# A change to a kernel

A Trainium2 kernel in raw Bass. Each change is traced through the code before it is run; then its result is given, and at the end why.

## The inputs

From the reference program:

~~~python
kernel_name = 'mk_conv_seq_d1_conv_nhwc192_r2_188ace'
~~~

The reference program's inputs, by name, type and shape:

~~~text
x: float32 [8, 64, 64, 96]
L0_conv_u_w: float32 [288, 96]
L0_conv_u_b: float32 [288]
L0_conv_v_w: float32 [288, 96]
L0_conv_v_b: float32 [288]
L0_conv_o_w: float32 [96, 288]
L0_conv_o_b: float32 [96]
L0_conv_rpe1_pos_w: float32 [256, 1]
L0_conv_rpe1_pos_b: float32 [256]
L0_conv_rpe1_lw: float32 [3, 256, 256]
L0_conv_rpe1_lb: float32 [3, 256]
L0_conv_rpe1_out_w: float32 [288, 256]
L0_conv_rpe1_out_b: float32 [288]
L0_conv_rpe2_pos_w: float32 [256, 1]
L0_conv_rpe2_pos_b: float32 [256]
L0_conv_rpe2_lw: float32 [3, 256, 256]
L0_conv_rpe2_lb: float32 [3, 256]
L0_conv_rpe2_out_w: float32 [288, 256]
L0_conv_rpe2_out_b: float32 [288]
~~~

## The kernel

This version passes the check below. Parts that the changes do not touch are left out, as marked.

~~~python
import itertools
import concourse.bass as bass
from concourse import mybir
from contextlib import ExitStack
IMAGES, HEIGHT, WIDTH, E = 8, 64, 64, 96
D = 288
RPE, LAYERS = 256, 3
EPS = 1e-8
P = 128
H = P // 2
NB = 4
STEPS = HEIGHT // 2
# ... lines 13 to 15 left out
NCH = 3
KW = (P, P, D - 2 * P)
REST = 3 * KW[2]
UNIT = 8
UNITS = D // UNIT
RC = RPE // P
TOK = NB * P
CH = 4
CHUNKS = STEPS // CH
# ... lines 25 to 28 left out
def tno_kernel(nc, x, x_eT, u_wT, u_b, v_wT, v_b, o_wT, o_b, pos_w, pos_b, lwT, lb, out_wT, out_b, out):
    f32, f32r, i32 = mybir.dt.float32, mybir.dt.float32r, mybir.dt.int32
    ALU, ACT, AX = mybir.AluOpType, mybir.ActivationFunctionType, mybir.AxisListType
    ctx = ExitStack()
    with ctx:
        base = -(-nc.sbuf_base // 32) * 32
        def place(name, shape, offset, dtype=f32):
            return nc.alloc_sbuf_tensor_at(name, shape, dtype, offset=base + offset)
        V_BYTES = STEPS * D * NB * 4
        v = place("v", [P, D // 2, STEPS * NB, 2], 0)
        free_rows = place("free_rows", [P, D // 2, 2, P], 0)
        def rows(first, count, width=P, partitions=slice(0, P)):
            return free_rows[partitions, first:first + count, 1, 0:width]
        CHUNK_ROWS = CH * NB
        FREE_CHUNKS = CHUNKS // 2
# ... lines 44 to 55 left out
        V = V_BYTES
        U_BYTES = D * NB * 4
        u_in = place("u_in", [P, CH, NB, D], V)
        x_e = place("x_e", [E, 2, TOK], V + 18432)
        x_e1 = place("x_e1", [E, CH, TOK], V + 18432)
        XHL = [22528, 32768]
        xh = [place(f"xh{k}", [KE, TOK], V + XHL[k], f32r) for k in range(2)]
        xl = [place(f"xl{k}", [KE, TOK], V + XHL[k] + 2048, f32r) for k in range(2)]
        xa = [place(f"xa{k}", [P, NB, E], V + (26624, 49152)[k]) for k in range(2)]
        u_out = place("u_out", [P, NB, D], V + 28160)
        g = place("g", [P, 5, TOK], V + 36864, f32r)
        g1 = [place(f"g1{k}", [P, 5, TOK], V + 26624 + 12288 * k, f32r) for k in range(2)]
        x_late = [place(f"x_late{k}", [P, CHUNK_ROWS, E], V + offset) for k, offset in enumerate((0, 13824, 36864))]
        def x_chunk(c):
            if c < FREE_CHUNKS:
                return rows(CHUNK_ROWS * c, CHUNK_ROWS, E)
            if c == FREE_CHUNKS:
                return free_rows[:, X_FREE:X_FREE + CHUNK_ROWS, 1, P - E:P]
            return x_late[c - FREE_CHUNKS - 1][:]
        x_n = place("x_n", [P, CH * NB, E], V + 22528)
        stage_place = [place(f"stage{k}", [P, 2, H, UNIT], V + U_BYTES * k) for k in range(CH)]
# ... lines 77 to 85 stand in the diff
        r_ones = place("r_ones", [P, P], V + 54528)
        r_posi = place("r_posi", [P, P], V + 55040, i32)
        wo_raw = place("wo_raw", [P, NCH, E], V + 20608)
        r_pw = place("r_pw", [P, 2, 2, RC], V + 20480)
        r_lb = place("r_lb", [P, 2, LAYERS, RC], V + 20512)
        K = V + 55552
        wv = place("wv", [KE, 2, D], K, f32r)
        wu = place("wu", [KE, 2, D], K + 2304, f32r)
        wo = place("wo", [P, 5, E], K + 4608, f32r)
        minus = place("minus", [P, 1], K + 6528)
        ident = place("ident", [P, P], K + 6560)
        swap = place("swap", [P, P], K + 7072)
        rn = place("rn", [P, ALL_STEPS * NB], K + 7584)
        n_tmp = place("n_tmp", [P, 3, CH * NB + 2], K + 8608)
# ... lines 100 to 103 left out
        X_BANK, O_BANK, Y_BANK = 6, 7, 4
# ... lines 105 to 109 left out
        u_dram = nc.dram_tensor("u_dram", (HALVES, STEPS, P, D * NB), f32, kind="Internal").ap()
        a_dram = nc.dram_tensor("a_dram", (2, UNITS, P, UNIT), f32, kind="Internal").ap()
        def sem(name):
            return ctx.enter_context(nc.semaphore(name))
        x_first_loaded, x_all_loaded = sem("x_first_loaded"), sem("x_all_loaded")
# ... lines 115 to 120 stand in the diff
        rpe_spread, rpe_normed, rpe_layer = sem("rpe_spread"), sem("rpe_normed"), sem("rpe_layer")
        a_ready, a_stored = sem("a_ready"), sem("a_stored")
        xn_loaded, squared, norms_summed, norms_ready = (
            sem("xn_loaded"), sem("squared"), sem("norms_summed"), sem("norms_ready"))
        xa_loaded = [sem(f"xa_loaded{k}") for k in range(2)]
        x_scaled, x_transposed, xh_ready, xl_ready = (
            sem("x_scaled"), sem("x_transposed"), sem("xh_ready"), sem("xl_ready"))
        projected, silu_done = sem("projected"), sem("silu_done")
        rows_set, g_rows_set = sem("rows_set"), sem("g_rows_set")
        ua_stored = [sem(f"ua_stored{k}") for k in range(2)]
        ub_stored = sem("ub_stored")
        u_loaded = [sem(f"u_loaded{k}") for k in range(CH)]
        ug_part, ug_ready, y_transposed = sem("ug_part"), sem("ug_ready"), sem("y_transposed")
        gh_ready, gl_ready = sem("gh_ready"), sem("gl_ready")
        o_projected, o_ready = sem("o_projected"), sem("o_ready")
        xe_loaded = [[sem(f"xe_loaded{h}{k}") for k in range((2, CH)[h])] for h in range(2)]
        o_stored = [[sem(f"o_stored{h}{k}") for k in range((2, CH)[h])] for h in range(2)]
        stage_loaded = [sem(f"stage_loaded{k}") for k in range(STAGES)]
        toepA_ready, toepB_ready = sem("toepA_ready"), sem("toepB_ready")
        vt_transposed, vt_ready = sem("vt_transposed"), sem("vt_ready")
        toep_zeroed = sem("toep_zeroed")
        columns_done, conv_done = sem("columns_done"), sem("conv_done")
# ... lines 143 to 149 stand in the diff
        def wait(engine, semaphore, count):
            if isinstance(count, int) and count <= 0:
                return
            engine.wait_ge(semaphore, count)
        def chunks(engine, body, alone=1, after=None, tail=2):
# ... lines 155 to 158 left out
            with engine.Fori(alone, CHUNKS - tail) as c:
                body(c, False, False)
            for c in range(CHUNKS - tail, CHUNKS):
                body(c, False, c == CHUNKS - 1)
        Y_PARTS, TILES = 3, 4
        def conv_through(engine, half, unit):
            before = half * (Y_PARTS * (UNITS - 1) + 1)
            if unit < UNITS - 1:
# ... lines 167 to 172 left out
        def _(sp):
            def rows_of(half, step, steps, i):
                j, first = step // (STEPS // 2), STEPS * half + 2 * (step % (STEPS // 2))
                return x[first:first + 2 * steps].rearrange("s (q c) (j i e) -> j i c (s q) e", q=2, j=2, i=2)[j, i]
            def tokens_of(array, half, step):
                j, first = step // (STEPS // 2), STEPS * half + 2 * (step % (STEPS // 2))
# ... lines 179 to 184 stand in the diff
                for i in range(2):
                    sp.dma_start(x_chunk(0)[H * i:H * i + H, NB * first:NB * (first + steps)],
                                 rows_of(0, first, steps, i)).then_inc(loaded, 16)
            for n, (weight, bias) in enumerate(((v_wT, v_b), (u_wT, u_b))):
                for array, partitions in ((weight, slice(0, E)), (bias, slice(E, KE))):
                    sp.dma_start(rows(W_RAW + NCH * n, NCH, E, partitions), array.rearrange("p (h q) -> p h q", h=NCH)
# ... lines 191 to 193 left out
            for n in range(2):
                for o in range(RC):
                    sp.dma_start(rows(lw_row(n, o, 0, 0), LAYERS * RC),
                                 lwT[n].rearrange("l (c p) (o q) -> o p (l c) q", p=P, q=P)[o]).then_inc(rpe_loaded, 16)
                for c in range(RC):
                    sp.dma_start(rows(OW + NCH * (RC * n + c), NCH, E),
                                 out_wT[n, P * c:P * c + P].rearrange("p (h q) -> p h q", h=NCH)).then_inc(rpe_loaded, 16)
                sp.dma_start(rows(OB + NCH * n, NCH, E, slice(0, 1)),
                             out_b[n:n + 1, :].rearrange("p (h q) -> p h q", h=NCH)).then_inc(rpe_loaded, 16)
# ... lines 203 to 208 left out
            def store_a(part):
                sp.wait_ge(a_ready, 2)
                units = slice(A_UNITS * part, A_UNITS * (part + 1))
                for n in range(2):
                    sp.dma_start(a_dram[n, units].rearrange("u k c -> k u c"),
                                 r_a[:, n].rearrange("p (u c) -> p u c", c=UNIT)[:, units]).then_inc(a_stored, 16)
            def load_norms(j):
                sp.wait_ge(norms_summed, 1 + CHUNKS + j)
                for i in range(2):
                    sp.dma_start(x_n[H * i:H * i + H], rows_of(1, CH * j, CH, i)).then_inc(xn_loaded, 16)
# ... lines 219 to 224 left out
            def store_u(half, t, source, stored):
                sp.wait_ge(silu_done, PAIRS * (STEPS * half + t) + PAIRS)
                sp.dma_start(u_dram[half, bass.ds(t, 1)].rearrange("s p m -> p (s m)"),
                             source.rearrange("p n c -> p (n c)")).then_inc(stored, 16)
# ... lines 229 to 237 left out
            def load_stage(half, n):
                k = n % STAGES
                if n >= STAGES:
                    sp.wait_ge(toepA_ready, UNITS * half + n - STAGES + 1)
                    sp.wait_ge(toepB_ready, 2 * (UNITS * half + n - STAGES + 1))
                src = a_dram[0, n]
                runs = bass.AP(src.tensor, src.offset, [[UNIT, H], [UNITS * P * UNIT, 2], [1, H * UNIT]])
                for i in range(2):
                    sp.dma_start(stage[half][k][H * i:H * i + H].rearrange("p a k c -> p a (k c)"), runs
                                 ).then_inc(stage_loaded[k], 16)
# ... lines 248 to 261 left out
            for c in range(CHUNKS):
                phase_a(c, c == 0, c == CHUNKS - 1)
            def phase_c(half):
                for n in range(STAGES, UNITS):
                    load_stage(half, n)
                    if half == 0 and n == NORMS_FROM + 1:
                        for k in range(2):
                            sp.wait_ge(ua_stored[k], 16 * (STEPS // 2))
# ... lines 270 to 272 left out
                    if half == 0 and n == UNITS - 2:
                        load_u(0, 2, 2)
                if half == 0:
                    sp.wait_ge(norms_summed, 1 + 2 * CHUNKS)
# ... lines 277 to 280 left out
                    load_u(1, 0, 0)
                for k in range(STAGES):
                    n = UNITS - STAGES + k
# ... lines 284 to 290 stand in the diff
                sp.wait_ge(x_transposed, STEPS + 1)
                load_xa(2, 2)
                def body(c, first, last):
                    for r in range(CH):
                        t = CH * c + r
                        if not (first and r == 0) and not (last and r > 0):
                            sp.wait_ge(y_transposed, NCH * t)
                            load_u(0, t + 3, r + 3)
# ... lines 299 to 313 stand in the diff
                for c in range(CHUNKS):
                    body(c, c == 0, c == CHUNKS - 1)
                store_out(0, STEPS - 1, STEPS - 1)
            def phase_b1():
                def body(c, first, last):
                    for r in range(CH):
                        t = CH * c + r
                        if not (first and r == 0) and not (last and r > 0):
                            sp.wait_ge(y_transposed, NCH * STEPS + NCH * t)
# ... lines 323 to 328 left out
                for c in range(CHUNKS):
                    body(c, c == 0, c == CHUNKS - 1)
# ... lines 331 to 341 left out
        def _(pool):
# ... lines 343 to 353 left out
            def scale(xs, source, r):
                factor = rn[:, bass.ds(xs * NB, NB)].unsqueeze(2).to_broadcast([P, NB, E])
                nc.gpsimd.tensor_tensor(out=xa[r % 2][:], in0=source, in1=factor, op=ALU.mult).then_inc(x_scaled, 1)
            def scale_a0(t, c, r):
                pool.wait_ge(norms_ready, 1 if isinstance(t, int) and t < FIRST else c + 2)
                wait(pool, x_transposed, t - 1)
                scale(t, x_chunk(c)[:, NB * r:NB * (r + 1)], r)
            def scale_a1(t, loads, chunk, r):
                pool.wait_ge(norms_ready, CHUNKS + chunk + 2)
                pool.wait_ge(xa_loaded[r % 2], 32 * loads)
                scale(STEPS + t, xa[r % 2][:], r)
            def square(source, target):
                nc.gpsimd.tensor_tensor(out=target, in0=source, in1=source, op=ALU.mult).then_inc(squared, 1)
            def square_a0(c, r):
                if r == 0:
                    pool.wait_ge(x_all_loaded, 32 * (c + 1))
                    pool.wait_ge(norms_summed, c + 1)
                square(x_chunk(c)[:, NB * r:NB * (r + 1)], x_sq[:, NB * r:NB * (r + 1)])
            def square_a1(j):
                pool.wait_ge(xn_loaded, 32 * (j + 1))
                square(x_n[:], x_n[:])
            def split_low(n, w):
                pool.wait_ge(w_split, n + 1)
                nc.gpsimd.tensor_tensor(out=w[:, 1].rearrange("p (h q) -> p h q", h=NCH),
                                        in0=rows(W_RAW + NCH * n, NCH, E, slice(0, KE)),
                                        in1=w[:, 0].rearrange("p (h q) -> p h q", h=NCH).bitcast(f32), op=ALU.subtract
                                        ).then_inc(w_lows, 1)
# ... lines 381 to 393 stand in the diff
                            square_a0(c + 2, k)
            for c in range(CHUNKS):
                phase_a(c, c == 0, c == CHUNKS - 1)
            def zero(tile, count):
                for k in range(2):
# ... lines 399 to 407 stand in the diff
                scale_a1(t, 1, 0, t)
            def gate(half, t, r, loads, start=0, end=D):
                pool.wait_ge(u_loaded[r % CH], 16 * CHUNKS * half + 16 * loads)
                tile = u_in[:, r % CH, :, start:end].rearrange("p n (c e) -> p n c e", e=2)
                return nc.gpsimd.tensor_tensor(
                    out=tile, in0=tile, in1=v[:, start // 2:end // 2, bass.ds(t * NB, NB)].rearrange("p c n e -> p n c e"),
                    op=ALU.mult)
            def open_b(half):
                conv_through(pool, half, EARLY // UNIT - 1)
                for t in range(1 + half):
                    gate(half, t, t, 1, 0, EARLY).then_inc(ug_part, 1)
                conv_through(pool, half, UNITS - 1)
# ... lines 420 to 423 left out
            def body0(c, first, last):
                for r in range(CH):
                    t = CH * c + r
                    if not (last and r == CH - 1):
                        gate(0, t + 1, r + 1, c + 1 + (r + 1) // CH).then_inc(ug_ready, 1)
                    if not (last and r >= CH - 2):
# ... lines 430 to 438 stand in the diff
                    if not (last and r == CH - 1) and not (first and r == 0):
                        gate(1, CH * c + (r + 1), r + 1, c + 1 + (r + 1) // CH).then_inc(ug_ready, 1)
            chunks(pool, body1)
        @block.scalar
        def _(act):
            act.dma_start(r_pw[:, 0], pos_w).then_inc(pos_loaded, 16)
            act.dma_start(r_pw[:, 1], pos_b).then_inc(pos_loaded, 16)
            def high_x(xs, r, bank=X_BANK):
                act.wait_ge(x_transposed, xs + 1)
                wait(act, projected, PAIRS * (xs - 1))
                nc.scalar.copy(xh[r % 2][0:E], ps[0:E, bank]).then_inc(xh_ready, 1)
            def silu(xs, pair, target, source):
                act.wait_ge(projected, PAIRS * xs + (pair + 1))
                nc.scalar.activation(target, source, ACT.Silu).then_inc(silu_done, 1)
# ... lines 453 to 455 left out
            def silu_v(half, t, pair):
                if half:
                    act.wait_ge(ug_ready, t + 1)
                silu(STEPS * half + t, pair, v[:, :, bass.ds(t * NB + 2 * pair, 2)],
# ... lines 460 to 463 left out
            def high_g(m, k, bank, tile, free):
                act.wait_ge(y_transposed, NCH * m + (k + 1))
                wait(act, o_projected, free)
                if k < 2:
                    nc.scalar.copy(tile[:, 2 * k], ps[:, bank]).then_inc(gh_ready, 1)
                else:
# ... lines 470 to 479 stand in the diff
                    t = CH * c + r
                    opening = first and r < FIRST
                    if not opening and not (last and r == CH - 1):
                        high_x(t + 1, r + 1)
                    for pair in range(2):
                        silu_v(0, t, pair)
                    if opening:
                        high_x(t + 1, r + 1)
                    for pair in range(2):
                        silu_u(0, t, pair, u_tile(0, r), ua_stored[r % 2], 16 * (2 * c + r // 2))
            for c in range(CHUNKS):
                phase_a(c, c == 0, c == CHUNKS - 1)
            def phase_c(half):
                def evacuate_vt(n):
                    N = UNITS * half + n
                    act.wait_ge(vt_transposed, N + 1)
                    wait(act, conv_done, N - 1)
                    nc.scalar.copy(vt[n % 2][:], ps[:, VT_BANK:VT_BANK + 2].rearrange("p b (c m) -> p (b c) m", m=P)
                                   ).then_inc(vt_ready, 1)
                def evacuate_y(n):
                    act.wait_ge(conv_done, UNITS * half + n + 1)
                    bank, pair, pairs = SET_BANK[n % 2], UNIT // 2 * n, UNIT // 4
                    nc.scalar.copy(v[:, pair:pair + pairs],
                                   ps[:, bank].rearrange("p (c e m) -> p c m e", e=2, m=P)).then_inc(conv_out, 1)
                    for i in range(2 if n < UNITS - 1 else 0):
                        to, of = slice(H * i, H * i + H), slice(H - H * i, P - H * i)
# ... lines 506 to 509 left out
                for n in range(UNITS):
                    if n:
                        evacuate_y(n - 1)
                    if n + 1 < UNITS:
                        evacuate_vt(n + 1)
                    elif half == 0:
                        high_x(STEPS, 0)
                evacuate_y(UNITS - 1)
            def body0(c, first, last):
                for r in range(CH):
                    t = CH * c + r
                    start = first and r == 0
                    if not start and not (last and r == CH - 1):
                        high_x(STEPS + t + 1, r + 1)
                    banks = [Y_BANK + (NCH * r + k) % 2 for k in range(NCH)]
# ... lines 525 to 530 stand in the diff
                        for pair in range(2):
                            silu_v(1, t, pair)
# ... lines 533 to 540 stand in the diff
                    for k in range(NCH):
                        high_g(STEPS + t, k, NCH * (r % 2) + k, g1[r % 2], 0 if first and r < 2 else STEPS + t - 1)
            phase_c(0)
            chunks(act, body0)
# ... lines 545 to 547 left out
        def _(dve):
            links = [0]
            def link(instruction):
                links[0] += 1
                instruction.then_inc(dve_chain, 1)
                dve.wait_ge(dve_chain, links[0])
            def inverse(total, root, inv):
                ts, stt = nc.vector.tensor_scalar, nc.vector.scalar_tensor_tensor
                steps = [lambda: ts(root.bitcast(i32), total.bitcast(i32), 1, None, ALU.logical_shift_right),
                         lambda: ts(root.bitcast(i32), root.bitcast(i32), float(ROOT_GUESS), None, ALU.add)]
                for _ in range(3):
                    steps += [lambda: nc.vector.reciprocal(inv, root),
                              lambda: stt(out=inv, in0=inv, scalar=0.5, in1=total, op0=ALU.mult, op1=ALU.mult),
                              lambda: stt(out=root, in0=root, scalar=0.5, in1=inv, op0=ALU.mult, op1=ALU.add)]
                return steps + [lambda: ts(root, root, EPS, None, ALU.add)]
            def set_x_rows(k):
                nc.vector.memset(xh[k][E:KE].bitcast(f32), 1.0).then_inc(rows_set, 1)
                nc.vector.memset(xl[k][E:KE].bitcast(f32), 0.0).then_inc(rows_set, 1)
            for k in range(2):
                set_x_rows(k)
            def norms(first_step, steps, batch, layer=None):
                cols = steps * NB
                wide = cols if layer is None else cols + 2
                total, root, inv = (n_tmp[:, k, 0:wide] for k in range(3))
                small = [lambda: nc.vector.tensor_scalar(total[:, 0:cols], total[:, 0:cols], 1.0 / E, None, ALU.mult)]
                small += inverse(total, root, inv)
                small += [lambda: nc.vector.reciprocal(rn[:, bass.ds(first_step * NB, cols)], root[:, 0:cols])]
                links = len(small) - 1
                def piece(k):
                    if k == 0:
                        dve.wait_ge(norms_summed, batch + 1)
                        if layer is not None:
                            dve.wait_ge(rpe_summed, layer + 1)
                            nc.vector.tensor_scalar(total[:, cols:wide], ps[:, R_BANK, 0:2 * P:P], 1.0 / RPE, None, ALU.mult)
                    else:
                        dve.wait_ge(norm_chain, links * batch + k)
                    small[k]().then_inc(norm_chain if k < links else norms_ready, 1)
                    if k == links and layer is not None:
                        link(nc.vector.reciprocal(inv[:, cols:wide], root[:, cols:wide]))
                        for n in range(2):
                            nc.vector.tensor_scalar(r_diag[:, n], ident[:], inv[:, cols + n:cols + n + 1], None,
                                                    ALU.mult).then_inc(rpe_diag, 1)
                return [lambda k=k: piece(k) for k in range(len(small))]
            def sum_squares(steps, x2, batch, squares):
# ... lines 592 to 600 stand in the diff
                return norms(STEPS + CH * j, CH, 1 + CHUNKS + j)
            def run(pieces):
                for piece in pieces:
                    piece()
            def rpe_square():
                nc.vector.tensor_tensor(out=rows(RSQ, 2 * RC), in0=rows(RH, 2 * RC), in1=rows(RH, 2 * RC), op=ALU.mult
                                        ).then_inc(rpe_squared, 1)
            def rpe_norm(layer):
                dve.wait_ge(rpe_spread, layer + 1)
                for c in range(RC):
                    nc.vector.scalar_tensor_tensor(out=r_in[:, :, c], in0=r_h[:, :, c], scalar=0.0,
                                                   in1=ps[:, R_BANK, 0:2 * P].rearrange("p (n k) -> p n k", n=2),
                                                   op0=ALU.max, op1=ALU.mult).then_inc(rpe_normed, 1)
            def rpe_finish(layer):
# ... lines 615 to 622 left out
                link(last)
                rpe_square()
            def rpe_out(n):
                dve.wait_ge(rpe_layer, LAYERS + 1 + n)
                nc.vector.tensor_copy(r_a[:, n], ps[:, R_BANK, 0:D]).then_inc(a_ready, 1)
            def low_x(xs, r, bank=X_BANK):
# ... lines 629 to 639 stand in the diff
                for c in range(RC):
                    last = nc.vector.tensor_scalar(r_h[:, n, c], r_pos[:], r_pw[:, 0, n, c:c + 1],
                                                   r_pw[:, 1, n, c:c + 1], ALU.mult, ALU.add)
# ... lines 643 to 674 stand in the diff
                        else:
                            rpe_out(0)
                    if isinstance(c, int) and c == LAYERS + 1 and r == 0:
                        rpe_out(1)
                    if r == 3 and not (isinstance(c, int) and c >= CHUNKS - 2):
                        sum_a0(c + 2)
            chunks(dve, phase_a, LAYERS + 2)
            def split_wo():
                w, bias = KW[2], slice(REST, REST + 2)
                dve.wait_ge(wo_loaded, 6 * 16)
                nc.vector.tensor_copy(wo[:, 0:4:2], wo_raw[:, 0:2]).then_inc(wo_split, 1)
                nc.vector.tensor_copy(wo[0:REST + 2, 4], wo_raw[0:REST + 2, 2]).then_inc(wo_split, 1)
                nc.vector.tensor_scalar(minus[bias], ident[bias, REST + 1:REST + 2], -1.0, None, ALU.mult
                                        ).then_inc(wo_split, 1)
                dve.wait_ge(wo_split, 3)
                nc.vector.tensor_tensor(out=wo[:, 1:4:2], in0=wo_raw[:, 0:2], in1=wo[:, 0:4:2].bitcast(f32),
                                        op=ALU.subtract).then_inc(wo_split, 1)
                nc.vector.tensor_tensor(out=wo[2 * w:REST, 4], in0=wo_raw[2 * w:REST, 2],
                                        in1=wo[2 * w:REST, 4].bitcast(f32), op=ALU.subtract).then_inc(wo_split, 1)
                nc.vector.scalar_tensor_tensor(out=wo[bias, 4], in0=wo[bias, 4].bitcast(f32), scalar=minus[bias],
                                               in1=wo_raw[bias, 2], op0=ALU.mult, op1=ALU.add).then_inc(wo_split, 1)
            split_wo()
            def phase_c(half):
                def toeplitz(axis, n):
                    N = UNITS * half + n
                    dve.wait_ge(stage_loaded[n % STAGES], 32 * ((UNITS // STAGES) * half + n // STAGES + 1))
                    if axis == 0:
                        nc.vector.tensor_copy(
                            toepA[n % 2][:], stage[half][n % STAGES][:, axis].rearrange("p k c -> p c k")[:, :, ::-1]
                        ).then_inc(toepA_ready, 1)
                        return
# ... lines 706 to 712 stand in the diff
                if half:
                    add_x(0, STEPS - 1, STEPS - 1, 16 * (STEPS // 2))
                dve.wait_ge(projected, PAIRS * STEPS * (half + 1))
                toeplitz(1, 0)
# ... lines 717 to 724 stand in the diff
                        dve.wait_ge(columns_done, TILES * (UNITS * half + n + 1))
                        toeplitz(0, n + 2)
                    if half == 0 and n % 4 == 0 and n >= NORMS_FROM:
# ... lines 728 to 739 stand in the diff
                for i in range(2):
                    to, of = slice(H * i, H * i + H), slice(H - H * i, P - H * i)
                    nc.vector.tensor_copy(v[to, UNIT // 2 * n + UNIT // 4:UNIT // 2 * (n + 1)],
                                          ps[of, SET_BANK[n % 2] + 1].rearrange("p (c e m) -> p c m e", e=2, m=P)
                                          ).then_inc(conv_crossed, 1)
            def set_rows(half, tiles):
                for tile in tiles:
                    nc.vector.memset(tile[REST:REST + 2, 4].bitcast(f32), 1.0).then_inc(g_rows_set, 1)
            def low_g(m, k, bank, tile):
                dve.wait_ge(gh_ready, (NCH + 1) * m + (k + 1 if k < 2 else k + 2))
# ... lines 750 to 754 left out
            def add_x(half, t, r, loads):
# ... lines 756 to 760 left out
                nc.vector.tensor_tensor(out=tile, in0=ps[0:E, bank], in1=tile, op=ALU.add).then_inc(o_ready, 1)
            def body0(c, first, last):
                for r in range(CH):
                    t = CH * c + r
                    start = first and r == 0
# ... lines 766 to 778 stand in the diff
                    if not first or r >= 2:
                        add_x(1, t - 2, r + 2, 16 * c + (16 if r >= 2 else 0))
                    for k in range(NCH):
                        low_g(STEPS + t, k, NCH * (r % 2) + k, g1[r % 2])
            phase_c(0)
            set_rows(0, [g])
            set_x_rows(1)
# ... lines 786 to 789 left out
            for t in range(STEPS - 2, STEPS):
                add_x(1, t, t, 16 * CHUNKS)
        @block.tensor
        def _(pe):
# ... lines 794 to 826 left out
            def transpose_x(xs, r, bank=X_BANK):
                pe.wait_ge(x_scaled, xs + 1)
                wait(pe, xl_ready, xs)
                for n in range(NB):
                    last = nc.tensor.transpose(ps[0:E, bank, n * P:(n + 1) * P], xa[r % 2][:, n], ident[:])
                last.then_inc(x_transposed, 1)
            def project(half, xs, r, pair):
                pe.wait_ge(xl_ready, xs + 1)
                wait(pe, silu_done, PAIRS * xs + pair + 1 - (A_SETS if half == 0 else 2))
# ... lines 836 to 842 left out
            def transpose_g(half, t, r, k, bank, free, early=False):
                m = STEPS * half + t
                if early:
                    pe.wait_ge(ug_part, half + 1)
                else:
                    pe.wait_ge(ug_ready, m + 1)
                wait(pe, gl_ready, free)
                columns = ps[0:KW[k], bank].rearrange("p (s i q c) -> p s q i c", s=2, i=2, q=2)
                for n in range(NB):
                    last = nc.tensor.transpose(columns[:, n // 2, n % 2], u_in[:, r % CH, n, k * P:k * P + KW[k]], ident[:])
                last.then_inc(y_transposed, 1)
            def project_out(m, tile, bank, free, which=range(NCH)):
                for k in which:
                    if k == 0:
                        wait(pe, o_ready, free)
                    pe.wait_ge(gl_ready, NCH * m + (k + 1))
# ... lines 859 to 886 left out
            def phase_a(c, first, last):
                for r in range(CH):
                    t = CH * c + r
                    opening = first and r < FIRST
# ... lines 891 to 904 left out
            def phase_c(half):
                def transpose_v(n):
                    N = UNITS * half + n
                    wait(pe, vt_ready, N)
                    for c in range(UNIT):
                        last = nc.tensor.transpose(ps[:, VT_BANK + c // NB, (c % NB) * P:(c % NB + 1) * P],
                                                   v[:, UNIT // 2 * n + c // 2, :, c % 2], (ident, swap)[c // NB][:])
                    last.then_inc(vt_transposed, 1)
                def along_columns(n):
                    N = UNITS * half + n
# ... lines 915 to 917 left out
                    for c in range(NB):
                        for i, o, b in ((0, 0, 0), (1, 1, 0), (0, 1, 1), (1, 0, 1)):
                            of, to, ch = slice(H * i, H * i + H), slice(H * o, H * o + H), NB * b + c
                            last = nc.tensor.matmul(ps[to, SET_BANK[n % 2] + b, c * P:(c + 1) * P],
                                                    toepA[n % 2][of, ch], v[of, UNIT // 2 * n + ch // 2, :, ch % 2],
                                                    start=(c == 0), stop=False, skip_group_check=True)
                            if c == NB - 1:
                                last.then_inc(columns_done, 1)
                def along_rows(n):
                    N = UNITS * half + n
                    if n < 2:
                        pe.wait_ge(toep_zeroed, 4 * half + 2 * n + 2)
                    pe.wait_ge(vt_ready, N + 1)
# ... lines 931 to 937 stand in the diff
                transpose_v(0)
                for n in range(UNITS):
                    if n < 2:
                        pe.wait_ge(silu_done, PAIRS * STEPS * (half + 1) - 1 + n)
                    along_columns(n)
                    if n + 1 < UNITS:
# ... lines 944 to 947 left out
            def body0(c, first, last):
                for r in range(CH):
                    t = CH * c + r
                    xs = STEPS + t
                    start = first and r == 0
                    banks = [Y_BANK + (NCH * r + k) % 2 for k in range(NCH)]
                    if start:
                        pe.wait_ge(rows_set, 6)
# ... lines 956 to 965 stand in the diff
                        for pair in range(2):
                            project(1, xs, r, pair)
                    transpose_g(0, t, r, 2, banks[2], NCH * t + 1)
                    project(1, xs, r, 2)
                    if start:
                        pe.wait_ge(g_rows_set, 1)
                        pe.wait_ge(wo_split, 6)
# ... lines 973 to 980 stand in the diff
                    start = first and r == 0
                    if start:
                        conv_through(pe, 1, UNITS - 2)
                    for k in range(NCH):
                        if start and k == 2:
                            conv_through(pe, 1, UNITS - 1)
                        transpose_g(1, t, r, k, NCH * (r % 2) + k, 0 if first and r < 2 else NCH * (STEPS - 2) + NCH * t + (k + 1), start and k < 2)
# ... lines 988 to 1026 left out
~~~

## The check

Each version is built for the chip and then run in the instruction-level simulator with its race detector on. The run must end, and the outputs must be finite and agree with the reference within bounds. A version can fail by a data race, a semaphore race, a deadlock, NaN or inf, wrong values, a read of memory that it has not written, or a refusal by the build. The simulator fills memory that was never written with NaN and refuses most reads of bytes that still belong to an earlier tile.

## Change 1, to the kernel above

~~~diff
--- before.py
+++ after.py
@@ -77,9 +77,11 @@
         STAGE_PLACES = ((0, 1, 3), (1, 2, 3))
         stage = [[stage_place[k] for k in places] for places in STAGE_PLACES]
         toepA = [place(f"toepA{k}", [P, UNIT, H], V + (50688, 52736)[k]) for k in range(2)]
-        toepB = [place(f"toepB{k}", [P, UNIT, P], V + (32768, 28672)[k]) for k in range(2)]
+        toepB0, toepB1, toepB2 = (place(f"toepB{k}", [P, UNIT, P], V + (32768, 18432, 28672)[k]) for k in range(3))
+        toepB = ((toepB0, toepB1), (toepB0, toepB2))
         vt = [place(f"vt{k}", [P, UNIT, P], V + (36864, 45056)[k]) for k in range(2)]
         x_sq = place("x_sq", [P, CH * NB, E], V + 43008)
+        x_sq1 = place("x_sq1", [P, CH * NB, E], V)
         r_a = place("r_a", [P, 2, D], V + 50688)
         r_diag = place("r_diag", [P, 2, P], V + 52992)
         r_pos = place("r_pos", [P, P], V + 54016)
@@ -115,6 +117,7 @@
         weights_loaded, wo_loaded, wo_split = sem("weights_loaded"), sem("wo_loaded"), sem("wo_split")
         w_split, w_lows = sem("w_split"), sem("w_lows")
         pos_loaded, rpe_loaded = sem("pos_loaded"), sem("rpe_loaded")
+        opening_squared = sem("opening_squared")
         zeroed, consts_ready, positions = sem("zeroed"), sem("consts_ready"), sem("positions")
         dve_chain, norm_chain = sem("dve_chain"), sem("norm_chain")
         rpe_squared, rpe_summed, rpe_diag = sem("rpe_squared"), sem("rpe_summed"), sem("rpe_diag")
@@ -143,7 +146,7 @@
         conv_out, conv_crossed = sem("conv_out"), sem("conv_crossed")
         FIRST = 2
         NORMS_FROM = 4
-        WARM = (12, 34, 8)
+        WARM = (12, 22, 8)
         A_UNITS = 4
         A_PARTS = UNITS // A_UNITS
         RPE_LOADS = 1 + 2 * (RC + RC + 1)
@@ -179,6 +182,8 @@
                 return array[first:first + 2].rearrange("s e (j m) -> j e s m", j=2)[j]
             def load_x_all(c):
                 wait(sp, x_all_loaded, 32 * c)
+                if c == FREE_CHUNKS + 1:
+                    sp.wait_ge(norms_summed, 3)
                 for i in range(2):
                     sp.dma_start(x_chunk(c)[H * i:H * i + H], rows_of(0, CH * c, CH, i)).then_inc(x_all_loaded, 16)
             for first, steps, loaded in ((0, FIRST, x_first_loaded), (FIRST, CH - FIRST, x_all_loaded)):
@@ -284,7 +289,7 @@
                     sp.wait_ge(toepA_ready, UNITS * half + n + 1)
                     sp.wait_ge(toepB_ready, 2 * (UNITS * half + n + 1))
                     load_u(half, STAGE_PLACES[half][k], STAGE_PLACES[half][k])
-                sp.wait_ge(columns_done, TILES * (UNITS * half + UNITS))
+                sp.wait_ge(conv_done, UNITS * half + UNITS)
                 for k in range((2, CH)[half]):
                     load_xe(half, k, k)
             def phase_b0():
@@ -299,15 +304,15 @@
                         if t + 3 < STEPS:
                             sp.wait_ge(x_transposed, STEPS + t + 2)
                             load_xa(t + 3, r + 1)
+                        if t >= STEPS - 2:
+                            sp.wait_ge(y_transposed, NCH * t)
+                            load_stage(1, t - (STEPS - 2))
                         if not first or r >= 2:
                             sp.wait_ge(o_stored[0][r % 2], 32 * c + 16 * (r // 2))
                             load_xe(0, t, r)
                         if not (first and r == 0):
                             store_out(0, t - 1, r + 1)
                         if t == STEPS - 1:
-                            sp.wait_ge(y_transposed, NCH * t)
-                            for n in range(2):
-                                load_stage(1, n)
                             sp.wait_ge(y_transposed, NCH * (t + 1))
                             load_stage(1, 2)
                         store_u(1, t, u_out, ub_stored)
@@ -381,13 +386,9 @@
             for t, (n, w) in enumerate(((0, wv), (1, wu))):
                 scale_a0(t, 0, t)
                 split_low(n, w)
-            for r in range(FIRST, CH):
-                scale_a0(r, 0, r)
-                for k in range(2 * (r - FIRST), 2 * (r - FIRST) + 2):
-                    square_a0(1, k)
             def phase_a(c, first, last):
                 for r in range(CH):
-                    if not first:
+                    if not (first and r < FIRST):
                         scale_a0(CH * c + r, c, r)
                     if c < CHUNKS - 2:
                         for k in (((), (), (0,), (1, 2, 3)) if first else ((), (0,), (1,), (2, 3)))[r]:
@@ -399,9 +400,9 @@
                     nc.gpsimd.memset(tile[H * k:H * k + H, :, H - H * k:P - H * k], 0.0).then_inc(toep_zeroed, 1)
                     pool.wait_ge(toep_zeroed, count + k + 1)
             pool.wait_ge(projected, PAIRS * STEPS)
-            zero(toepB[0], 0)
-            pool.wait_ge(ua_stored[1], 16 * (STEPS // 2))
-            zero(toepB[1], 2)
+            zero(toepB[0][0], 0)
+            pool.wait_ge(wo_split, 6)
+            zero(toepB[0][1], 2)
             for j in range(CHUNKS):
                 square_a1(j)
             for t in range(2):
@@ -430,9 +431,9 @@
                         scale_a1(t + 2, 2 * c + (r // 2 + 2), c + (r + 2) // CH, r)
             chunks(pool, body0)
             pool.wait_ge(projected, 2 * PAIRS * STEPS)
-            zero(toepB[0], 4)
+            zero(toepB[1][0], 4)
             pool.wait_ge(ub_stored, 16 * STEPS)
-            zero(toepB[1], 6)
+            zero(toepB[1][1], 6)
             open_b(1)
             def body1(c, first, last):
                 for r in range(CH):
@@ -470,10 +471,16 @@
                     w = KW[2]
                     nc.scalar.copy(tile[0:w, 4], ps[0:w, bank]).then_inc(gh_ready, 1)
                     nc.scalar.copy(tile[2 * w:3 * w, 4], ps[0:w, bank]).then_inc(gh_ready, 1)
+            def squares_of(source, target, chunk):
+                act.wait_ge(x_all_loaded, 32 * (chunk + 1))
+                nc.scalar.activation(target, source, ACT.Square).then_inc(opening_squared, 1)
+            late = slice(NB * FIRST, NB * CH)
+            squares_of(x_chunk(0)[:, late], x_sq[:, late], 0)
             act.wait_ge(weights_loaded, 4 * 16)
             for n, w in enumerate((wv, wu)):
                 nc.scalar.copy(w[:, 0].rearrange("p (h q) -> p h q", h=NCH), rows(W_RAW + NCH * n, NCH, E, slice(0, KE))
                                ).then_inc(w_split, 1)
+            squares_of(x_chunk(1), x_sq1[:], 1)
             high_x(0, 0)
             def phase_a(c, first, last):
                 for r in range(CH):
@@ -525,6 +532,7 @@
                     if start:
                         for pair in range(2):
                             silu_v(1, t, pair)
+                        high_x(STEPS + 1, 1)
                     for k in range(2):
                         high_g(t, k, banks[k], g, t)
                     if not start:
@@ -533,8 +541,6 @@
                     high_g(t, 2, banks[2], g, t)
                     for pair in range(2):
                         silu_u(1, t, pair, u_out, ub_stored, 16 * t)
-                    if start:
-                        high_x(STEPS + 1, 1)
             def body1(c, first, last):
                 for r in range(CH):
                     t = CH * c + r
@@ -592,9 +598,9 @@
                 dve.wait_ge(squared, squares)
                 nc.vector.reduce_sum(n_tmp[:, 0, 0:steps * NB], x2, axis=AX.X).then_inc(norms_summed, 1)
             def sum_a0(c):
-                sum_squares(CH, x_sq[:], c + 1, CH * c)
+                sum_squares(CH, x_sq[:], c + 1, CH * (c - 1))
             def sum_a1(j):
-                sum_squares(CH, x_n[:], 1 + CHUNKS + j, CH * (CHUNKS - 1) + j + 1)
+                sum_squares(CH, x_n[:], 1 + CHUNKS + j, CH * (CHUNKS - 2) + j + 1)
             def norms_a0(c, layer=None):
                 return norms(CH * c, CH, c + 1, layer)
             def norms_a1(j):
@@ -629,11 +635,8 @@
                 dve.wait_ge(xh_ready, xs + 1)
                 nc.vector.tensor_tensor(out=xl[r % 2][0:E], in0=ps[0:E, bank], in1=xh[r % 2][0:E].bitcast(f32),
                                         op=ALU.subtract).then_inc(xl_ready, 1)
-            def squares_of(first, steps):
-                tiles = slice(NB * first, NB * (first + steps))
-                link(nc.vector.tensor_tensor(out=x_sq[:, tiles], in0=x_chunk(0)[:, tiles], in1=x_chunk(0)[:, tiles],
-                                             op=ALU.mult))
-                nc.vector.reduce_sum(n_tmp[:, 0, 0:steps * NB], x_sq[:, tiles], axis=AX.X).then_inc(norms_summed, 1)
+            def sum_opening(first, steps, squares):
+                nc.vector.reduce_sum(n_tmp[:, 0, 0:steps * NB], squares, axis=AX.X).then_inc(norms_summed, 1)
             dve.wait_ge(pos_loaded, 2 * 16)
             dve.wait_ge(positions, 2)
             for n in range(2):
@@ -643,32 +646,34 @@
             link(last)
             rpe_square()
             dve.wait_ge(x_first_loaded, 32)
-            squares_of(0, FIRST)
+            early = slice(0, NB * FIRST)
+            link(nc.vector.tensor_tensor(out=x_sq[:, early], in0=x_chunk(0)[:, early], in1=x_chunk(0)[:, early],
+                                         op=ALU.mult))
+            sum_opening(0, FIRST, x_sq[:, early])
             run(norms(0, FIRST, 0))
-            dve.wait_ge(x_all_loaded, 32)
-            dve.wait_ge(x_scaled, 1)
-            squares_of(FIRST, CH - FIRST)
+            dve.wait_ge(opening_squared, 1)
+            sum_opening(FIRST, CH - FIRST, x_sq[:, NB * FIRST:NB * CH])
+            opening = norms(FIRST, CH - FIRST, 1, 0)
+            run(opening[:6])
             low_x(0, 0)
-            opening = norms(FIRST, CH - FIRST, 1, 0)
-            run(opening[:9])
+            run(opening[6:])
+            dve.wait_ge(opening_squared, 2)
+            sum_opening(CH, CH, x_sq1[:])
             low_x(1, 1)
-            run(opening[9:])
             def phase_a(c, first, last):
                 networks = isinstance(c, int) and c <= LAYERS
                 for r in range(CH):
                     if not (last and r == CH - 1) and not (first and r == 0):
                         low_x(CH * c + (r + 1), r + 1)
-                    if first and r == 1:
-                        sum_a0(1)
                     if r == 0 and not last:
                         pieces = norms_a0(c + 1, c if networks and not first else None)
-                    if r < 2 and not last and not first:
+                    if r < 2 and not last:
                         half_way = len(pieces) // 2
+                        if first:
+                            half_way = (len(pieces), 0)[r]
                         run(pieces[half_way * r:half_way * (r + 1)])
                     if networks and r == 2:
                         rpe_norm(c)
-                    if first and r == 2:
-                        run(pieces)
                     if networks and r == 3:
                         if c < LAYERS:
                             rpe_finish(c)
@@ -706,7 +711,7 @@
                     for k in range(2):
                         rows = slice(H * k, H * k + H)
                         nc.vector.tensor_copy(
-                            toepB[n % 2][rows, :, rows],
+                            toepB[half][n % 2][rows, :, rows],
                             stage[half][n % STAGES][rows, axis].rearrange("p k c -> p c k")[:, :, ::-1]
                         ).then_inc(toepB_ready, 1)
                 toeplitz(0, 0)
@@ -717,8 +722,6 @@
                 toeplitz(0, 1)
                 if half:
                     dve.wait_ge(ub_stored, 16 * STEPS)
-                else:
-                    dve.wait_ge(ua_stored[1], 16 * (STEPS // 2))
                 toeplitz(1, 1)
                 for n in range(UNITS):
                     if n + 2 < UNITS:
@@ -728,12 +731,13 @@
                         sum_a1((n - NORMS_FROM) // 4)
                         pieces = iter(norms_a1((n - NORMS_FROM) // 4))
                     if half == 0 and n >= NORMS_FROM:
-                        run(itertools.islice(pieces, 4))
+                        run(itertools.islice(pieces, 5))
+                    if half == 0 and n == UNITS - 1:
+                        set_x_rows(0)
                     if n + 2 < UNITS:
                         dve.wait_ge(conv_done, UNITS * half + n + 1)
                         toeplitz(1, n + 2)
                 if half == 0:
-                    set_x_rows(0)
                     low_x(STEPS, 0)
                 dve.wait_ge(conv_done, UNITS * (half + 1))
                 n = UNITS - 1
@@ -766,13 +770,13 @@
                     if not start and not (last and r == CH - 1):
                         low_x(STEPS + t + 1, r + 1)
                     banks = [Y_BANK + (NCH * r + k) % 2 for k in range(NCH)]
+                    if start:
+                        low_x(STEPS + 1, 1)
                     low_g(t, 0, banks[0], g)
                     low_g(t, 1, banks[1], g)
                     if not start:
                         add_x(0, t - 1, r + 1, 32 * c + 16 * ((r - 1) // 2) + 16)
                     low_g(t, 2, banks[2], g)
-                    if start:
-                        low_x(STEPS + 1, 1)
             def body1(c, first, last):
                 for r in range(CH):
                     t = CH * c + r
@@ -931,7 +935,7 @@
                     pe.wait_ge(toepB_ready, 2 * (N + 1))
                     for c in range(UNIT):
                         last = nc.tensor.matmul(ps[:, SET_BANK[n % 2] + c // NB, (c % NB) * P:(c % NB + 1) * P],
-                                                vt[n % 2][:, c], toepB[n % 2][:, c],
+                                                vt[n % 2][:, c], toepB[half][n % 2][:, c],
                                                 start=False, stop=True, skip_group_check=True)
                     last.then_inc(conv_done, 1)
                 pe.wait_ge(silu_done, PAIRS * STEPS * (half + 1) - 2)
@@ -956,10 +960,11 @@
                         for pair in range(2):
                             conv_through(pe, 0, UNITS - 2 + pair)
                             project(1, xs, r, pair)
+                        transpose_x(xs + 1, 1)
                     elif not (last and r == CH - 1):
                         transpose_x(xs + 1, r + 1)
                     for k in range(2):
-                        transpose_g(0, t, r, k, banks[k], 0 if start else NCH * t + (k - 1))
+                        transpose_g(0, t, r, k, banks[k], 0 if start else NCH * t + (k - 1), start)
                     if not start:
                         if first and r == 1:
                             pe.wait_ge(rows_set, 8)
@@ -973,8 +978,6 @@
                     project_out(t, g, O_BANK, t, range(2))
                     project(1, xs, r, 3)
                     project_out(t, g, O_BANK, t, (2,))
-                    if start:
-                        transpose_x(xs + 1, 1)
             def body1(c, first, last):
                 for r in range(CH):
                     t = CH * c + r
~~~

### Trace

1. Hunks in order.
   - Layout: `toepB0/1/2` at V+32768, 18432, 28672, 4096 B each. Half 0 uses (0,1) and half 1 uses (0,2). `x_sq1` is at V+0, 6144 B.
   - New semaphore `opening_squared`. `WARM` middle 34 to 22.
   - SP: `load_x_all(5)` gains `norms_summed` 3. The x_e loads wait `conv_done` instead of `columns_done`. `load_stage(1, 0..1)` moves to t=30 and t=31.
   - Pool: chunk-1 squares removed, and scales 2 and 3 go into `phase_a`. Zeroing uses the new tiles, with `wo_split` 6 in place of `ua_stored[1]`.
   - ACT: two Square activations. `high_x(STEPS+1,1)` is earlier.
   - DVE: square counts, opening order, `islice` 5, `set_x_rows(0)` at n=35, `ua_stored` wait dropped, `low_x(STEPS+1,1)` earlier.
   - PE: `transpose_x(xs+1,1)` earlier, `early=start` in half 0, `toepB[half]`.

2. Bytes of `x_sq1`, V+0..6144. Sharers are `x_late0` (chunk 5, same bytes), u_in slots 0 and 1, and stage 0 and 1. CHUNKS=8 and FREE_CHUNKS=4, so chunk 5 is `FREE_CHUNKS + 1`. ACT writes `x_sq1`, and DVE reads it in `sum_opening(CH, CH, x_sq1[:])`, which is the third `norms_summed` increment (early, late, chunk 1). Does the chunk-5 DMA overtake? `sp.wait_ge(norms_summed, 3)` closes it. The stage and u_in users come after chunk 5.

3. Bytes of `x_sq`. DVE writes columns 0..7 and ACT writes 8..15, which are disjoint. Pool first writes chunk 2 after `pool.wait_ge(norms_summed, c + 1)` with c=2, that is 3, so both readers are done. The ACT sources are guarded by `x_all_loaded` 32 and 64. `load_x_all` waits 32*c before each issue, so the counts cannot mix between chunks; steps 0 and 1 use `x_first_loaded`. Square on ScalarE over SBUF operands is legal.

4. Counts of `squared`. Pool now squares chunks 2..7, 4 each, 24 in all. `sum_a0(2)` waits 4*(2-1)=4, and `sum_a0(7)` waits 24. `sum_a1(0)` waits 4*6+1=25 and `sum_a1(7)` waits 32. These agree. Batches are 0, 1, 2 in the opening, and `sum_a0(2)` is batch 3, so `norms_summed` keeps its meaning; `norms_a0(1)` is batch 2 and waits 3.

5. `norms` pieces: 1 + (2 + 9 + 1) + 1 = 14, links 13. Opening runs [:6] then [6:], all 14. In `phase_a(0)`, r=0 has half_way 14 and runs [0:14]; r=1 has half_way 0 and runs nothing. Later chunks use 7 and 7. `islice` 5 gives 5+5+4 over three units, so the batch begun at n=32 ends at n=34. Does the third opening sum overwrite `n_tmp[:,0]` while it is read? Each read of `total` is followed by a piece that waits `norm_chain`, so it has completed.

6. Opening cycle? DVE now needs `opening[0]` (`rpe_summed` 1) before `low_x(0,0)`, where before it came after. `rpe_square()` is issued ahead of `x_first_loaded`, so its input is early, but the PE opening (859-886) is left out; a cycle would need the PE to wait on `xl_ready` before its first network sum. No printed line shows that.

7. ACT now needs chunk 1 (`x_all_loaded` 64) before `high_x(0,0)`. Where `load_x_all(1)` is called is left out. Its printed wait is only `x_all_loaded` 32, with no compute, and weights are issued ahead. `norms_summed` 3 needs only `low_x(0,0)`, the Squares and the norms pieces, so SP blocking on chunk 5 depends on nothing SP is shown to issue afterwards. Pool reaches scale 2 with `norms_ready` 2 and `x_transposed` 1, then square 2 with `norms_summed` 3, which DVE signals before `low_x(1,1)`. No printed loop.

8. The removed `dve.wait_ge(x_scaled, 1)`: batch 1 writes `rn` columns 8..15, while scales 0 and 1 read 0..7. Nothing shared.

9. Half-0 `toepB1`, V+18432..22528. Sharers: `x_late1` up to 19968, `r_pw`/`r_lb` 20480..20560, `wo_raw` 20608..21760, `x_e` 18432..22528 and, in half 1, `x_e1` from 18432. xh0 and x_n start exactly at 22528. Pool zeroes after `projected` 128 and `wo_split` 6. The former implies chunk 6 was squared and scaled; the latter is DVE's last read of `wo_raw`, after its network steps. DVE's own `toeplitz(1, 1)` writes after its reads of `wo_raw` with no semaphore between them. Is that a hazard? It is write-after-read on one engine. The Trainium skill describes the VectorE queue as strict FIFO with stale hazards measured for read-after-write; the reads lie several long copies and the `projected` wait earlier. Off-diagonal and diagonal blocks are disjoint between Pool and DVE.

10. Dropped `ua_stored[1]`: it protected u_out (28160..32768), which the old `toepB[1]` at 28672 overlapped. The new half-0 tile does not. `x_n` reaches 28672, 512 B into u_out, but its DMA is SP's to order; those call sites are left out and unchanged, and the Pool wait never guarded that DMA.

11. `x_e` now follows `toepB1`. The last reader is n=35 in `along_rows`, whose last matmul increments `conv_done` to 36. SP waits exactly 36, or 72 in half 1. All load_stage issues precede the wait, so conv can reach it.

12. Half 1: `toepB2` is zeroed after `ub_stored` 512 and DVE waits the same. `toepB0` overlaps xh1/xl1 (32768..36864) and is zeroed after `projected` 256. Zero counts 0, 2, 4, 6 match the PE's `4 * half + 2 * n + 2`.

13. Stage moves. Half 1 places are (1,2,3). At t=30, `y_transposed` 90 means steps 0..29 are transposed, so slot 1 (step 29) is free. At t=31, 93 frees slot 2 (step 30). At 96, slot 3. The last `load_u` is at t=28 for step 31. Does SP block earlier than needed work? Step-29 transposes need `gl_ready` and gates, with DVE's `add_x(0, 28)` fed by `load_xe(0, 28)` already issued. Step 30 needs `silu_u(1, 29)`, thus the store of step 28, also issued. No loop.

14. `set_x_rows(0)` at n=35 writes xh0/xl0 rows over x_n; the last x_n reader `sum_a1(7)` was completed through `norms_summed` at n=32. `rows_set` still goes 4, 6, 8.

15. Start of `body0`. PE projects pairs 0 and 1, then `transpose_x(33)`: `x_scaled` 34 comes from Pool's two scales before `open_b`, and `xl_ready` 33 from `low_x(STEPS, 0)`. ACT runs two `silu_v`, then `high_x(33)` with `projected` 128 met. DVE `low_x(33)` then waits `xh_ready` 34. The orders on the three engines agree. xh1 over toepB0: ACT's closing `evacuate_y(UNITS - 1)` waited `conv_done` 36, and DVE waited it too. Bank 6 is handed over by `x_transposed`, `xh_ready`, `xl_ready`.

16. Half-0 early transposes wait `ug_part` 1 for k=0 and 1, columns 0..255. `open_b(0)` gates `0, EARLY` and increments once. EARLY is left out, but half 1 already transposes k<2 on the same bound. Are banks 4 and 5 released without `ug_ready`? The PE itself runs `conv_through(pe, 0, UNITS - 2 + pair)` for 34 and 35 first. k=2 keeps `ug_ready` 1.

17. Weighing: every reused region has a printed closing line, and the counts agree. The riskiest new access is the half-0 `toepB1` over `wo_raw` and `x_e`, closed by `pool.wait_ge(wo_split, 6)` and `sp.wait_ge(conv_done, ...)`. The remaining doubt is the opening order against the left-out PE lines. The forecast is a pass.

Verdict before the run: it passes the check (chance of passing: 79 in 100).

### Result

The version failed with a data race.

~~~text
RaceCondition: Single-core race (core 0)
WRITE(toepB1_75) without proper synchronization with prior op READ(wo_raw_86) which is DVE instruction #222, but this WRITE is only synchronized with DVE instructions through #221.
Prior Instruction I-3685 : DVE TensorTensor wait:S[wo_split]>=3 out=[dt.float32r@wo_91_set+96:[[480, 128], [192, 2], [1, 96]]] in=[dt.float32@wo_raw_86_set:[[288, 128], [1, 192]], dt.float32@wo_91_set:[[480, 128], [192, 2], [1, 96]]] op=AluOpType.subtract  update:S[wo_split]++1
Current Instruction I-3697 : DVE TensorCopy wait:S[stage_loaded1]>=32 out=[dt.float32@toepB1_75_set:[[1024, 64], [128, 8], [1, 64]]] in=[dt.float32@stage1_69_set+1016:[[1024, 64], [1, 8], [-8, 64]]]  update:S[toepB_ready]++1
~~~

## Trying a fix

Step 9 found this pair and dismissed it. DVE instruction #222, the `wo[:, 1:4:2]` subtract, reads `wo_raw`; the `toepB1` copy is synchronized only through #221, the `wo_split` 3 wait. DVE itself needs `wo_split` 6 before `toeplitz(1, 1)`, covering all three reads.

~~~diff
--- before.py
+++ after.py
@@ -723,4 +723,6 @@
                 if half:
                     dve.wait_ge(ub_stored, 16 * STEPS)
+                else:
+                    dve.wait_ge(wo_split, 6)
                 toeplitz(1, 1)
                 for n in range(UNITS):
~~~

The wait to 6 makes DVE observe the completion of all three final `wo_raw` reads before its first write of the half-0 `toepB1`. DVE issued all six increments in `split_wo()`, so the wait cannot deadlock, and no count changes. The remaining risk is a second fault hidden behind the first, in the moved stage loads, the earlier opening of `body0` or the left-out lines. No printed line shows one, so a pass is likely. Chance of passing: 85 in 100.

The patched version passed the check.

The run confirms the repair: the race is gone and nothing else shows; the patched version was not run on a chip. The patch cures the fault, since DVE now waits for completion of the last `wo_raw` reads. It keeps the whole change; DVE gives up only the freedom to start `toeplitz(1, 1)` before those finish. The same wait at the end of `split_wo()` would also serve, but would hold back `toeplitz(0, 0)` too.

## Why change 1 failed

The race detector decides: program order on DVE is not synchronization. Before the change `toepB[1]` and `wo_raw` shared no byte, so no wait was needed. On a chip harm is unlikely. The Trainium skill calls the VectorE queue strict FIFO, and its measured stale case, a read-after-write, vanished with one intervening DVE op; several stand between here. No chip run exists.

The trace in hindsight. Step 9 went wrong. It named the very pair, then dismissed it because the queue is FIFO and several long copies and the `projected` wait lie between. That is an argument about issue order and timing; no line orders the completion, though the check includes a race detector.

The `projected` count shows that the PE's projections finished. The `wo_split` increments belong to DVE's later operations, and no printed line makes `projected` depend on them.

The kernel showed the requirement: `link` increments `dve_chain` and has DVE wait for it, and `split_wo` has DVE wait for its own first three increments. Comparing those with the six in all leaves three reads of `wo_raw` uncovered.

Step 17 is false too. `pool.wait_ge(wo_split, 6)` closes only Pool's zeroing, not DVE's write, so "every reused region has a printed closing line" did not hold. Step 10 was right that the dropped wait guarded `u_out`, but did not ask what DVE needed in its place. The patched version supplies it.

To carry over. When a tile moves onto bytes that the same VectorE stream read earlier, find for every writing engine a wait, or on VectorE itself a wait or an explicit drain, that covers the last read's completion. A wait on Pool that DVE does not in turn wait for, or several intervening VectorE instructions, does not satisfy this race detector.
